# A change to a kernel

A Trainium2 kernel in Tile for eight cores. Each change is traced through the code before it is run; then its result is given, and at the end why.

## The inputs

From the reference program:

~~~python
kernel_name = 'mk_rec_standalone_d1_rec_r8_745814'
_drawn_inputs = setup_float32
def setup_float32(seed: int=0):
    np.random.seed(seed)
    _w = jnp.asarray
    def _rec_inputs():
        import jax
        import jax.numpy as jnp
        _rk = jax.random.key(0)
        r_x0 = -0.000292821 + 1.00034 * jax.random.normal(jax.random.fold_in(_rk, 1), (512, 32, 64), jnp.float32)
        return r_x0
    r_x0 = _rec_inputs()
    def _L0_rec_setup():
        import jax, jax.numpy as jnp
        import numpy as np
        B, M, D = (256, 32, 64)
        SIZES = (128, 128, 128)
        def _cin(x0, Ws, bs):
            h = x0
            outs = []
            n = len(Ws)
            for i in range(n):
                H = h.shape[1]
                Wk = Ws[i].reshape(Ws[i].shape[0], H, M)
                xk = jax.nn.relu(jnp.einsum('bhd,bmd,ohm->bod', h, x0, Wk) + bs[i][None, :, None])
                if i != n - 1:
                    half = xk.shape[1] // 2
                    outs.append(xk[:, :half])
                    h = xk[:, half:]
                else:
                    outs.append(xk)
            return jnp.concatenate([o.sum(axis=-1) for o in outs], axis=1)
        key = jax.random.key(0)
        ks = jax.random.split(key, 7)
        x0 = jax.random.normal(ks[0], (B, M, D), dtype=jnp.float32)
        inp = {'x0': x0}
        prev = M
        for i, s in enumerate(SIZES):
            inp[f'W{i + 1}'] = jax.random.normal(ks[1 + 2 * i], (s, prev * M), dtype=jnp.float32) * 0.05
            inp[f'b{i + 1}'] = jnp.zeros((s,), dtype=jnp.float32)
            prev = s // 2 if i != len(SIZES) - 1 else s
        return inp
    _L0_rec_all = _L0_rec_setup()
    _L0_rec_in = {k: v for k, v in _L0_rec_all.items() if k in ('W1', 'b1', 'W2', 'b2', 'W3', 'b3')}
    del _L0_rec_all
    return {'r_x0': r_x0, 'L0_rec_W1': _L0_rec_in['W1'], 'L0_rec_b1': _L0_rec_in['b1'], 'L0_rec_W2': _L0_rec_in['W2'], 'L0_rec_b2': _L0_rec_in['b2'], 'L0_rec_W3': _L0_rec_in['W3'], 'L0_rec_b3': _L0_rec_in['b3']}
def setup_float32(seed=0):
    import zlib
    import numpy as np
    out = dict(_drawn_inputs(seed))
    spreads = {'L0_rec_b1': (0.0, 0.34), 'L0_rec_b2': (0.0, 0.398), 'L0_rec_b3': (0.0, 0.358)}
    factors = {}
    for name, (base, spread) in spreads.items():
        noise = np.random.default_rng([zlib.crc32(name.encode()), seed]).standard_normal(out[name].shape)
        drawn = base * np.exp(spread * noise) if base else spread * noise
        out[name] = jnp.asarray(drawn.astype(out[name].dtype))
    for name, factor in factors.items():
        out[name] = (out[name] * factor).astype(out[name].dtype)
    return out
def setup_inputs():
    return {k: jnp.asarray(v).astype(jnp.bfloat16) for k, v in setup_float32(0).items()}
~~~

## The kernel

This version passes the check below.

~~~python
import concourse.bass as bass
from concourse import mybir
from concourse.masks import make_identity
BF = mybir.dt.bfloat16
F32 = mybir.dt.float32
ALU = mybir.AluOpType
ACT = mybir.ActivationFunctionType
AX = mybir.AxisListType
NCH = 8
CW = 512
def input_shard_spec():
    return {"r_x0": (("core_a", "core_b", "hbm"), None, None)}
def view(t, off, dims):
    base = t[:]
    return bass.AP(base.tensor, base.offset + off, [list(base.ap[0])] + [list(d) for d in dims])
def kernel(tc, ins, outs):
    nc = tc.nc
    with (
        tc.sbuf_pool(name="const", bufs=1) as cp,
        tc.sbuf_pool(name="bp", bufs=4) as bp,
        tc.sbuf_pool(name="b1p", bufs=3) as b1p,
        tc.sbuf_pool(name="zp", bufs=9) as zp,
        tc.sbuf_pool(name="zgp", bufs=10) as zgp,
        tc.sbuf_pool(name="ap", bufs=3) as ap_,
        tc.psum_pool(name="ps1", bufs=4) as ps1,
        tc.psum_pool(name="ps2", bufs=1) as ps2,
        tc.psum_pool(name="ps3", bufs=1) as ps3,
        tc.psum_pool(name="psb", bufs=2) as psb,
        tc.tile_pool(name="dram", bufs=1, space=bass.MemoryType.DRAM) as dp,
        tc.manual_schedule(),
        nc.allow_low_precision(reason="bf16 operands; sums are fp32 inside, stored at output precision"),
    ):
        body(tc, nc, ins, outs, cp, bp, b1p, zp, zgp, ap_, ps1, ps2, ps3, psb, dp)
def body(tc, nc, ins, outs, cp, bp, b1p, zp, zgp, ap_, ps1, ps2, ps3, psb, dp):
    x, out = ins["r_x0"], outs[0]
    W1, W2, W3 = ins["L0_rec_W1"], ins["L0_rec_W2"], ins["L0_rec_W3"]
    xt = x[:, :, :].rearrange("b m d -> m b d")
    xm = dp.tile([48, 4096], BF, name="xm")
    A1 = cp.tile([128, 4096], BF, name="A1")
    xs0 = cp.tile([32, CW], BF, name="xs0")
    xr0 = cp.tile([128, 2, CW], BF, name="xr0")
    xr1 = cp.tile([128, 2, CW], BF, name="xr1")
    zr = cp.tile([128, 2, CW], BF, name="zr")
    w1 = cp.tile([128, 48, 32], BF, name="w1")
    w2 = cp.tile([128, 4096], BF, name="w2")
    w3 = cp.tile([128, 4096], BF, name="w3")
    braw = cp.tile([128, 3], BF, name="braw")
    bias = cp.tile([128, 3], F32, name="bias")
    ident = cp.tile([128, 128], BF, name="ident")
    id2 = cp.tile([128, 64], BF, name="id2")
    E = cp.tile([128, 4, 128], BF, name="E")
    S = cp.tile([32, 4, 128], BF, name="S")
    I4 = cp.tile([32, 128], BF, name="I4")
    xs = cp.tile([32, CW], BF, name="xs")
    wd = cp.tile([128, 32, 48], BF, name="wd")
    V = cp.tile([128, 20, 32], BF, name="V")
    w1T = cp.tile([128, 5, 128], BF, name="w1T")
    wT = [cp.tile([128, 16, 128], BF, name=f"wT{i}") for i in range(2)]
    acc12 = cp.tile([128, 64], BF, name="acc12")
    acc3 = cp.tile([128, 64], F32, name="acc3")
    acc3b = cp.tile([128, 64], BF, name="acc3b")
    xmf = xm[:, :]
    def bd(v, d=64):
        return v.rearrange("m (b d) -> m b d", d=64)
    def xrows(row, dims, lo, n):
        return bass.AP(xmf.tensor, xmf.offset + row * 4096 + lo, [list(d) for d in dims] + [[1, n]])
    xc0 = xt[:, 0:8]
    nc.scalar.dma_start(out=w1[:, 0:32, :], in_=W1[:, :])
    nc.sync.dma_start(out=bd(xs[:]), in_=xc0)
    nc.sync.dma_start(out=bd(xm[0:32, 0:1024]), in_=xt[:, 0:16])
    nc.scalar.dma_start(out=bd(xs0[0:16, :]), in_=xc0[16:32])
    nc.sync.dma_start(out=bd(xm[32:48, 0:1024]), in_=xt[0:16, 0:16])
    nc.scalar.dma_start(out=bd(xs0[16:32, :]), in_=xc0[0:16])
    nc.sync.dma_start(out=w2[:, 2032:4080], in_=W2[:, :])
    nc.scalar.preload_act_table(ACT.Relu)
    warm = cp.tile([128, CW], BF, name="warm")
    nc.vector.memset(warm[:], 0.0)
    nc.gpsimd.memset(ident[:], 0.0)
    make_identity(nc, ident[:], nomemset=True)
    for i, n in enumerate(("L0_rec_b1", "L0_rec_b2", "L0_rec_b3")):
        nc.gpsimd.dma_start(out=braw[:, i : i + 1], in_=ins[n][:].unsqueeze(1))
    pw = ps2.tile([128, CW], F32, name="p2")
    for _ in range(6):
        nc.tensor.matmul(pw[:], warm[:, 0:128], warm[:], start=True, stop=True)
    nc.vector.tensor_reduce(
        out=id2[:, 0:32], in_=ident[:].rearrange("p (r c) -> p c r", r=4), axis=AX.X, op=ALU.add
    )
    nc.vector.tensor_copy(out=id2[:, 32:64], in_=id2[:, 0:32])
    idb = id2[0:32, :]
    nc.vector.tensor_copy(
        out=S[:].rearrange("p t (g i) -> p t g i", g=4),
        in_=bass.AP(idb.tensor, idb.offset, [list(idb.ap[0]), [4, 4], [1, 4], [1, 32]]),
    )
    nc.vector.tensor_copy(
        out=I4[:].rearrange("p (g i) -> p g i", g=4),
        in_=id2[0:32, 0:32].unsqueeze(1).broadcast_to([32, 4, 32]),
    )
    for r in range(2):
        rs = slice(32 * r, 32 * r + 32)
        src = ident[rs, :]
        src = bass.AP(src.tensor, src.offset + 36 * r, [list(src.ap[0]), [1, 4], [16, 2], [0, 64]])
        dst = E[rs].rearrange("p k (j h) -> p k j h", j=2)
        nc.gpsimd.tensor_copy(out=dst, in_=src)
    A2 = [None] * NCH
    A3 = [None] * NCH
    S12 = [None] * NCH
    B = [None] * NCH
    B1 = [None] * NCH
    P1 = [None] * NCH
    Z1 = [None] * NCH
    pa = psb.tile([128, CW], F32, name="pb")
    nc.tensor.matmul(pa[:], I4[:], xs[:], start=True, stop=True, tile_position=(0, 0))
    pb1 = [ps1.tile([128, CW], F32, name="p1") for _ in range(4)]
    for t in range(4):
        nc.tensor.matmul(pb1[t][:], S[:, t], xs[:], start=True, stop=True, tile_position=(0, 0))
    z = zp.tile([128, 4, CW], BF, name="z")
    b1 = b1p.tile([128, 4, CW], BF, name="b1")
    nc.scalar.copy(out=A1[:, 0:CW], in_=pa[:])
    for t in (2, 3):
        nc.scalar.copy(out=b1[:, t], in_=pb1[t][:])
    nc.gpsimd.tensor_tensor(out=z[:, 3], in0=A1[:, 0:CW], in1=b1[:, 3], op=ALU.mult)
    Z1[0] = z
    nc.vector.tensor_copy(out=w1[:, 32:48, :], in_=w1[:, 0:16, :])
    nc.vector.tensor_copy(out=wd[:, :, 0:32], in_=w1[:, 0:32, :])
    nc.vector.tensor_copy(out=wd[:, :, 32:48], in_=w1[:, 0:32, 0:16])
    nc.vector.tensor_tensor(
        out=V[:, 1:16, :], in0=view(wd, 1, [[1, 15], [49, 32]]), in1=view(w1, 32, [[32, 15], [33, 32]]), op=ALU.add
    )
    nc.vector.tensor_copy(out=V[:, 0, :], in_=view(wd, 0, [[49, 32]]))
    nc.vector.tensor_copy(out=V[:, 16:20, :], in_=view(wd, 16, [[0, 4], [49, 32]]))
    for t in (0, 1):
        nc.vector.tensor_tensor(out=z[:, t], in0=A1[:, 0:CW], in1=pb1[t][:], op=ALU.mult)
    nc.vector.tensor_tensor(out=z[:, 2], in0=A1[:, 0:CW], in1=b1[:, 2], op=ALU.mult)
    nc.vector.tensor_tensor(out=zr[0:32, 0], in0=xs[:], in1=xs0[:], op=ALU.mult)
    pt = psb.tile([128, 1024], BF, name="pb")
    for t in range(5):
        nc.tensor.transpose(
            pt[:, 128 * t : 128 * t + 128], V[:, 4 * t : 4 * t + 4, :].rearrange("p s i -> p (s i)"), ident[:]
        )
    nc.scalar.copy(out=w1T[:], in_=pt[:, 0:640].rearrange("p (t o) -> p t o", o=128))
    def load_l1(c):
        lo = c * CW
        nc.sync.dma_start(out=A1[:, lo : lo + CW], in_=xrows(0, [[0, 4], [4096, 32]], lo, CW))
        b1 = b1p.tile([128, 4, CW], BF, name="b1")
        for t in range(4):
            nc.sync.dma_start(out=b1[:, t], in_=xrows(4 * t, [[4096, 4], [4096, 32]], lo, CW))
        B1[c] = b1
    def load_b(c, hfs=(0, 1)):
        lo = c * CW
        if B[c] is None:
            B[c] = bp.tile([128, 16, CW], BF, name="b")
        for hf in hfs:
            for j in range(2):
                nc.sync.dma_start(
                    out=B[c][64 * j : 64 * j + 64, 8 * hf : 8 * hf + 8],
                    in_=xrows(16 * j + 8 * hf, [[0, 64], [4096, 8]], lo, CW),
                )
    def load_xr(q):
        for xr, row in ((xr0, 0), (xr1, 16)):
            nc.sync.dma_start(out=xr[:, q], in_=xrows(row, [[CW, 4], [4096, 32]], 4 * q * CW, CW))
    def sel_b(c, ks):
        if B[c] is None:
            B[c] = bp.tile([128, 16, CW], BF, name="b")
        for k in ks:
            r, kk = divmod(k, 4)
            rs = slice(32 * r, 32 * r + 32)
            p = psb.tile([128, CW], F32, name="pb")
            nc.tensor.matmul(
                p[:], E[rs, kk], A1[rs, c * CW : (c + 1) * CW], start=True, stop=True, tile_position=(32 * r, 0)
            )
            nc.scalar.copy(out=B[c][:, k], in_=p[:])
    def rem_mm(c):
        g, q = c % 4, c // 4
        P1[c] = ps1.tile([128, CW], F32, name="p1")
        rs = slice(32 * g, 32 * g + 32)
        nc.tensor.matmul(P1[c][:], w1T[rs, 4], zr[rs, q], start=True, stop=False, tile_position=(32 * g, 0))
    def rem(q, cs):
        nc.vector.tensor_tensor(out=zr[:, q], in0=xr0[:, q], in1=xr1[:, q], op=ALU.mult)
        for c in cs:
            rem_mm(c)
    def z1(c):
        lo = c * CW
        z = zp.tile([128, 4, CW], BF, name="z")
        nc.vector.tensor_tensor(
            out=z[:], in0=A1[:, lo : lo + CW].unsqueeze(1).broadcast_to([128, 4, CW]), in1=B1[c][:], op=ALU.mult
        )
        Z1[c] = z
    def l1(c):
        p = P1[c]
        for t in range(4):
            nc.tensor.matmul(p[:], w1T[:, t], Z1[c][:, t], start=False, stop=t == 3)
        a2 = ap_.tile([128, CW], BF, name="a2")
        s12 = ap_.tile([128, CW], BF, name="s12")
        nc.scalar.activation(a2[0:64], p[64:128], ACT.Relu, bias=bias[64:128, 0:1])
        nc.scalar.activation(a2[64:128], p[64:128], ACT.Relu, bias=bias[64:128, 0:1])
        nc.scalar.activation(s12[0:64], p[0:64], ACT.Relu, bias=bias[0:64, 0:1])
        A2[c], S12[c] = a2, s12
    def prods(c, a, npool, order=tuple(range(0, 16, 4))):
        nd = 16 - npool
        zs = []
        for k in range(nd, 16):
            zg = zgp.tile([128, CW], BF, name="zg")
            nc.gpsimd.tensor_tensor(out=zg[:], in0=a[:], in1=B[c][:, k], op=ALU.mult)
            zs.append((k, zg[:]))
        zd = []
        k = 0
        while k < nd:
            n = min(4, nd - k)
            z = zp.tile([128, 4, CW], BF, name="z")
            nc.vector.tensor_tensor(
                out=z[:, 0:n], in0=a[:].unsqueeze(1).broadcast_to([128, n, CW]), in1=B[c][:, k : k + n], op=ALU.mult
            )
            zd += [(k + i, z[:, i]) for i in range(n)]
            k += n
        return zd + zs
    Z2 = [None] * NCH
    Z3 = [None] * NCH
    def l2(c):
        p = ps2.tile([128, CW], F32, name="p2")
        for i, (k, zz) in enumerate(Z2[c]):
            nc.tensor.matmul(p[:], wT[0][:, k], zz, start=i == 0, stop=i == 15)
        a3 = ap_.tile([128, CW], BF, name="a3")
        nc.scalar.activation(a3[0:64], p[64:128], ACT.Relu, bias=bias[64:128, 1:2])
        nc.scalar.activation(a3[64:128], p[64:128], ACT.Relu, bias=bias[64:128, 1:2])
        nc.scalar.activation(S12[c][64:128], p[0:64], ACT.Relu, bias=bias[0:64, 1:2])
        A3[c] = a3
    def l3(c):
        p = ps3.tile([128, CW], F32, name="p3")
        for i, (k, zz) in enumerate(Z3[c]):
            nc.tensor.matmul(p[:], wT[1][:, k], zz, start=i == 0, stop=i == 15)
        r = ap_.tile([128, CW], BF, name="r3")
        for b in range(8):
            nc.scalar.activation(
                r[:, 64 * b : 64 * b + 64], p[:, 64 * b : 64 * b + 64], ACT.Relu,
                bias=bias[:, 2:3], accum_out=acc3[:, 8 * c + b : 8 * c + b + 1],
            )
    def red(c):
        nc.vector.tensor_reduce(
            out=acc12[:, 8 * c : 8 * c + 8], in_=S12[c][:].rearrange("p (b d) -> p b d", d=64), axis=AX.X, op=ALU.add
        )
    def wprep(i, dve):
        w, T = (w2, w3)[i], wT[i]
        if dve:
            nc.vector.tensor_copy(out=w[:, 0:2032], in_=w[:, 2032:4064])
        else:
            nc.gpsimd.tensor_copy(out=w[:, 0:2032], in_=w[:, 2032:4064])
        for hf in range(2):
            pt = psb.tile([128, 1024], BF, name="pb")
            for kk in range(8):
                k = 8 * hf + kk
                nc.tensor.transpose(pt[:, 128 * kk : 128 * kk + 128], w[:, k : k + 32 * 127 + 1 : 32], ident[:])
            dst, src = T[:, 8 * hf : 8 * hf + 8], pt[:].rearrange("p (t o) -> p t o", o=128)
            if dve:
                nc.vector.tensor_copy(out=dst, in_=src)
            else:
                nc.scalar.copy(out=dst, in_=src)
    nc.vector.tensor_copy(out=bias[:], in_=braw[:])
    load_b(0, (1,))
    load_l1(1)
    nc.sync.dma_start(out=bd(xm[0:32, 1024:4096]), in_=xt[:, 16:64])
    nc.sync.dma_start(out=bd(xm[32:48, 1024:4096]), in_=xt[0:16, 16:64])
    load_b(1, (1,))
    load_xr(0)
    nc.sync.dma_start(out=w3[:, 2032:4080], in_=W3[:, :])
    load_l1(2)
    load_b(2)
    sel_b(0, range(0, 3))
    rem_mm(0)
    l1(0)
    wprep(0, True)
    sel_b(0, range(3, 8))
    Z2[0] = prods(0, A2[0], 4)
    z1(1)
    rem(0, (1, 2, 3))
    l1(1)
    sel_b(1, range(0, 8))
    load_l1(3)
    load_xr(1)
    z1(2)
    wprep(1, False)
    every = [cp.tile([48, 8, 256], BF, name="every0"), cp.tile([16, 8, 256], BF, name="every1")]
    fins = [cp.tile([48, 256], BF, name="fin0"), cp.tile([16, 256], BF, name="fin1")]
    def finish(i, lo, n):
        nc.vector.tensor_copy(out=acc3b[:, lo : lo + n], in_=acc3[:, lo : lo + n])
        pf = psb.tile([128, 1024], BF, name="pb")
        nc.tensor.transpose(pf[0:n, 0:128], acc12[:, lo : lo + n], ident[:])
        nc.tensor.transpose(pf[0:n, 128:256], acc3b[:, lo : lo + n], ident[:])
        nc.vector.tensor_copy(out=fins[i][:], in_=pf[0:n, 0:256])
    def send(cc, i):
        inc = cc.remote_dma_broadcast_einops(
            every[i][:], fins[i][:], remote_sem=cc.sems[i], repeat="R p f -> S p R f"
        )
        cc.wait_inc(cc.sems[i], inc, acquire=[every[i][:]])
    def store(i, lo, n):
        nc.sync.dma_start(out=out[:, :].rearrange("(r p) f -> p r f", r=8)[lo : lo + n], in_=every[i][:])
    def period(p):
        if p >= 1:
            Z3[p - 1] = prods(p - 1, A3[p - 1], 3)
        if p < NCH:
            l2(p)
        if p + 3 < NCH:
            z1(p + 3)
        if p + 1 < NCH:
            Z2[p + 1] = prods(p + 1, A2[p + 1], 4)
        if p >= 1:
            red(p - 1)
        if p + 3 < NCH:
            load_b(p + 3)
        if p + 4 < NCH:
            load_l1(p + 4)
        if p + 2 < NCH:
            if p + 2 == 4:
                rem(1, (4, 5, 6, 7))
            l1(p + 2)
        if p >= 1:
            l3(p - 1)
    for p in range(NCH - 1):
        period(p)
    with tc.collective(replica_groups=[list(range(8))], shared_outs=[every[0][:], every[1][:]], sems=2) as cc:
        finish(0, 0, 48)
        send(cc, 0)
        store(0, 0, 48)
        period(NCH - 1)
        Z3[7] = prods(7, A3[7], 3)
        red(7)
        l3(7)
        finish(1, 48, 16)
        send(cc, 1)
        store(1, 48, 16)
~~~

## The check

Each version is built for the chip and then run in the instruction-level simulator with its race detector on. The run must end, and the outputs must be finite and agree with the reference within bounds. A version can fail by a data race, a semaphore race, a deadlock, NaN or inf, wrong values, a read of memory that it has not written, or a refusal by the build. The simulator fills memory that was never written with NaN and refuses most reads of bytes that still belong to an earlier tile. Tile gives a tile its slot at its first write; tiles of one tag take their slots in the order in which the code first writes them, while other ready work may be reordered; a deadlock over slots is found when the kernel is built.

## Change 1, to the kernel above

~~~diff
--- before.py
+++ after.py
@@ -23,23 +23,22 @@
         tc.sbuf_pool(name="zgp", bufs=10) as zgp,
         tc.sbuf_pool(name="ap", bufs=3) as ap_,
         tc.psum_pool(name="ps1", bufs=4) as ps1,
-        tc.psum_pool(name="ps2", bufs=1) as ps2,
-        tc.psum_pool(name="ps3", bufs=1) as ps3,
-        tc.psum_pool(name="psb", bufs=2) as psb,
+        tc.psum_pool(name="psb", bufs=4) as psb,
         tc.tile_pool(name="dram", bufs=1, space=bass.MemoryType.DRAM) as dp,
         tc.manual_schedule(),
         nc.allow_low_precision(reason="bf16 operands; sums are fp32 inside, stored at output precision"),
     ):
-        body(tc, nc, ins, outs, cp, bp, b1p, zp, zgp, ap_, ps1, ps2, ps3, psb, dp)
-def body(tc, nc, ins, outs, cp, bp, b1p, zp, zgp, ap_, ps1, ps2, ps3, psb, dp):
+        body(tc, nc, ins, outs, cp, bp, b1p, zp, zgp, ap_, ps1, psb, dp)
+def body(tc, nc, ins, outs, cp, bp, b1p, zp, zgp, ap_, ps1, psb, dp):
     x, out = ins["r_x0"], outs[0]
     W1, W2, W3 = ins["L0_rec_W1"], ins["L0_rec_W2"], ins["L0_rec_W3"]
     xt = x[:, :, :].rearrange("b m d -> m b d")
     xm = dp.tile([48, 4096], BF, name="xm")
     A1 = cp.tile([128, 4096], BF, name="A1")
-    xs0 = cp.tile([32, CW], BF, name="xs0")
+    xr01 = cp.tile([32, 2, CW], BF, name="xr01")
     xr0 = cp.tile([128, 2, CW], BF, name="xr0")
     xr1 = cp.tile([128, 2, CW], BF, name="xr1")
+    zr01 = cp.tile([32, 2, CW], BF, name="zr01")
     zr = cp.tile([128, 2, CW], BF, name="zr")
     w1 = cp.tile([128, 48, 32], BF, name="w1")
     w2 = cp.tile([128, 4096], BF, name="w2")
@@ -48,10 +47,11 @@
     bias = cp.tile([128, 3], F32, name="bias")
     ident = cp.tile([128, 128], BF, name="ident")
     id2 = cp.tile([128, 64], BF, name="id2")
-    E = cp.tile([128, 4, 128], BF, name="E")
-    S = cp.tile([32, 4, 128], BF, name="S")
-    I4 = cp.tile([32, 128], BF, name="I4")
-    xs = cp.tile([32, CW], BF, name="xs")
+    E = cp.tile([128, 8, 128], BF, name="E")
+    S = cp.tile([128, 4, 128], BF, name="S")
+    I4 = cp.tile([128, 128], BF, name="I4")
+    xs = cp.tile([128, CW], BF, name="xs")
+    warm = cp.tile([128, CW], BF, name="warm")
     wd = cp.tile([128, 32, 48], BF, name="wd")
     V = cp.tile([128, 20, 32], BF, name="V")
     w1T = cp.tile([128, 5, 128], BF, name="w1T")
@@ -64,43 +64,6 @@
         return v.rearrange("m (b d) -> m b d", d=64)
     def xrows(row, dims, lo, n):
         return bass.AP(xmf.tensor, xmf.offset + row * 4096 + lo, [list(d) for d in dims] + [[1, n]])
-    xc0 = xt[:, 0:8]
-    nc.scalar.dma_start(out=w1[:, 0:32, :], in_=W1[:, :])
-    nc.sync.dma_start(out=bd(xs[:]), in_=xc0)
-    nc.sync.dma_start(out=bd(xm[0:32, 0:1024]), in_=xt[:, 0:16])
-    nc.scalar.dma_start(out=bd(xs0[0:16, :]), in_=xc0[16:32])
-    nc.sync.dma_start(out=bd(xm[32:48, 0:1024]), in_=xt[0:16, 0:16])
-    nc.scalar.dma_start(out=bd(xs0[16:32, :]), in_=xc0[0:16])
-    nc.sync.dma_start(out=w2[:, 2032:4080], in_=W2[:, :])
-    nc.scalar.preload_act_table(ACT.Relu)
-    warm = cp.tile([128, CW], BF, name="warm")
-    nc.vector.memset(warm[:], 0.0)
-    nc.gpsimd.memset(ident[:], 0.0)
-    make_identity(nc, ident[:], nomemset=True)
-    for i, n in enumerate(("L0_rec_b1", "L0_rec_b2", "L0_rec_b3")):
-        nc.gpsimd.dma_start(out=braw[:, i : i + 1], in_=ins[n][:].unsqueeze(1))
-    pw = ps2.tile([128, CW], F32, name="p2")
-    for _ in range(6):
-        nc.tensor.matmul(pw[:], warm[:, 0:128], warm[:], start=True, stop=True)
-    nc.vector.tensor_reduce(
-        out=id2[:, 0:32], in_=ident[:].rearrange("p (r c) -> p c r", r=4), axis=AX.X, op=ALU.add
-    )
-    nc.vector.tensor_copy(out=id2[:, 32:64], in_=id2[:, 0:32])
-    idb = id2[0:32, :]
-    nc.vector.tensor_copy(
-        out=S[:].rearrange("p t (g i) -> p t g i", g=4),
-        in_=bass.AP(idb.tensor, idb.offset, [list(idb.ap[0]), [4, 4], [1, 4], [1, 32]]),
-    )
-    nc.vector.tensor_copy(
-        out=I4[:].rearrange("p (g i) -> p g i", g=4),
-        in_=id2[0:32, 0:32].unsqueeze(1).broadcast_to([32, 4, 32]),
-    )
-    for r in range(2):
-        rs = slice(32 * r, 32 * r + 32)
-        src = ident[rs, :]
-        src = bass.AP(src.tensor, src.offset + 36 * r, [list(src.ap[0]), [1, 4], [16, 2], [0, 64]])
-        dst = E[rs].rearrange("p k (j h) -> p k j h", j=2)
-        nc.gpsimd.tensor_copy(out=dst, in_=src)
     A2 = [None] * NCH
     A3 = [None] * NCH
     S12 = [None] * NCH
@@ -108,36 +71,12 @@
     B1 = [None] * NCH
     P1 = [None] * NCH
     Z1 = [None] * NCH
-    pa = psb.tile([128, CW], F32, name="pb")
-    nc.tensor.matmul(pa[:], I4[:], xs[:], start=True, stop=True, tile_position=(0, 0))
-    pb1 = [ps1.tile([128, CW], F32, name="p1") for _ in range(4)]
-    for t in range(4):
-        nc.tensor.matmul(pb1[t][:], S[:, t], xs[:], start=True, stop=True, tile_position=(0, 0))
-    z = zp.tile([128, 4, CW], BF, name="z")
-    b1 = b1p.tile([128, 4, CW], BF, name="b1")
-    nc.scalar.copy(out=A1[:, 0:CW], in_=pa[:])
-    for t in (2, 3):
-        nc.scalar.copy(out=b1[:, t], in_=pb1[t][:])
-    nc.gpsimd.tensor_tensor(out=z[:, 3], in0=A1[:, 0:CW], in1=b1[:, 3], op=ALU.mult)
-    Z1[0] = z
-    nc.vector.tensor_copy(out=w1[:, 32:48, :], in_=w1[:, 0:16, :])
-    nc.vector.tensor_copy(out=wd[:, :, 0:32], in_=w1[:, 0:32, :])
-    nc.vector.tensor_copy(out=wd[:, :, 32:48], in_=w1[:, 0:32, 0:16])
-    nc.vector.tensor_tensor(
-        out=V[:, 1:16, :], in0=view(wd, 1, [[1, 15], [49, 32]]), in1=view(w1, 32, [[32, 15], [33, 32]]), op=ALU.add
-    )
-    nc.vector.tensor_copy(out=V[:, 0, :], in_=view(wd, 0, [[49, 32]]))
-    nc.vector.tensor_copy(out=V[:, 16:20, :], in_=view(wd, 16, [[0, 4], [49, 32]]))
-    for t in (0, 1):
-        nc.vector.tensor_tensor(out=z[:, t], in0=A1[:, 0:CW], in1=pb1[t][:], op=ALU.mult)
-    nc.vector.tensor_tensor(out=z[:, 2], in0=A1[:, 0:CW], in1=b1[:, 2], op=ALU.mult)
-    nc.vector.tensor_tensor(out=zr[0:32, 0], in0=xs[:], in1=xs0[:], op=ALU.mult)
-    pt = psb.tile([128, 1024], BF, name="pb")
-    for t in range(5):
-        nc.tensor.transpose(
-            pt[:, 128 * t : 128 * t + 128], V[:, 4 * t : 4 * t + 4, :].rearrange("p s i -> p (s i)"), ident[:]
-        )
-    nc.scalar.copy(out=w1T[:], in_=pt[:, 0:640].rearrange("p (t o) -> p t o", o=128))
+    Z2 = [None] * NCH
+    Z3 = [None] * NCH
+    def stage_x(lo, hi):
+        b = slice(lo // 64, hi // 64)
+        nc.sync.dma_start(out=bd(xm[0:32, lo:hi]), in_=xt[:, b])
+        nc.sync.dma_start(out=bd(xm[32:48, lo:hi]), in_=xt[0:16, b])
     def load_l1(c):
         lo = c * CW
         nc.sync.dma_start(out=A1[:, lo : lo + CW], in_=xrows(0, [[0, 4], [4096, 32]], lo, CW))
@@ -155,29 +94,28 @@
                     out=B[c][64 * j : 64 * j + 64, 8 * hf : 8 * hf + 8],
                     in_=xrows(16 * j + 8 * hf, [[0, 64], [4096, 8]], lo, CW),
                 )
-    def load_xr(q):
-        for xr, row in ((xr0, 0), (xr1, 16)):
-            nc.sync.dma_start(out=xr[:, q], in_=xrows(row, [[CW, 4], [4096, 32]], 4 * q * CW, CW))
     def sel_b(c, ks):
-        if B[c] is None:
-            B[c] = bp.tile([128, 16, CW], BF, name="b")
         for k in ks:
-            r, kk = divmod(k, 4)
-            rs = slice(32 * r, 32 * r + 32)
             p = psb.tile([128, CW], F32, name="pb")
-            nc.tensor.matmul(
-                p[:], E[rs, kk], A1[rs, c * CW : (c + 1) * CW], start=True, stop=True, tile_position=(32 * r, 0)
-            )
+            nc.tensor.matmul(p[:], E[:, k], A1[:, c * CW : (c + 1) * CW], start=True, stop=True)
             nc.scalar.copy(out=B[c][:, k], in_=p[:])
-    def rem_mm(c):
-        g, q = c % 4, c // 4
+    def rem_mm(c, g, zz):
         P1[c] = ps1.tile([128, CW], F32, name="p1")
         rs = slice(32 * g, 32 * g + 32)
-        nc.tensor.matmul(P1[c][:], w1T[rs, 4], zr[rs, q], start=True, stop=False, tile_position=(32 * g, 0))
-    def rem(q, cs):
-        nc.vector.tensor_tensor(out=zr[:, q], in0=xr0[:, q], in1=xr1[:, q], op=ALU.mult)
-        for c in cs:
-            rem_mm(c)
+        nc.tensor.matmul(P1[c][:], w1T[rs, 4], zz, start=True, stop=False, tile_position=(32 * g, 0))
+    def rem01(c):
+        nc.vector.tensor_tensor(
+            out=zr01[:, c], in0=A1[0:32, c * CW : (c + 1) * CW], in1=xr01[:, c], op=ALU.mult
+        )
+    def load_xr(q, c, n):
+        for xr, row in ((xr0, 0), (xr1, 16)):
+            nc.sync.dma_start(out=xr[0 : 32 * n, q], in_=xrows(row, [[CW, n], [4096, 32]], c * CW, CW))
+    def rem(q, c, n):
+        nc.vector.tensor_tensor(
+            out=zr[0 : 32 * n, q], in0=xr0[0 : 32 * n, q], in1=xr1[0 : 32 * n, q], op=ALU.mult
+        )
+        for g in range(n):
+            rem_mm(c + g, g, zr[32 * g : 32 * g + 32, q])
     def z1(c):
         lo = c * CW
         z = zp.tile([128, 4, CW], BF, name="z")
@@ -190,44 +128,48 @@
         for t in range(4):
             nc.tensor.matmul(p[:], w1T[:, t], Z1[c][:, t], start=False, stop=t == 3)
         a2 = ap_.tile([128, CW], BF, name="a2")
-        s12 = ap_.tile([128, CW], BF, name="s12")
         nc.scalar.activation(a2[0:64], p[64:128], ACT.Relu, bias=bias[64:128, 0:1])
         nc.scalar.activation(a2[64:128], p[64:128], ACT.Relu, bias=bias[64:128, 0:1])
-        nc.scalar.activation(s12[0:64], p[0:64], ACT.Relu, bias=bias[0:64, 0:1])
-        A2[c], S12[c] = a2, s12
-    def prods(c, a, npool, order=tuple(range(0, 16, 4))):
+        A2[c] = a2
+    def s1(c):
+        s12 = ap_.tile([128, CW], BF, name="s12")
+        nc.scalar.activation(s12[0:64], P1[c][0:64], ACT.Relu, bias=bias[0:64, 0:1])
+        S12[c] = s12
+    def prod_v(c, a, ks):
+        n, k = len(ks), ks[0]
+        z = zp.tile([128, 4, CW], BF, name="z")
+        nc.vector.tensor_tensor(
+            out=z[:, 0:n], in0=a[:].unsqueeze(1).broadcast_to([128, n, CW]), in1=B[c][:, k : k + n], op=ALU.mult
+        )
+        return [(k + i, z[:, i]) for i in range(n)]
+    def prod_g(c, a, k):
+        zg = zgp.tile([128, CW], BF, name="zg")
+        nc.gpsimd.tensor_tensor(out=zg[:], in0=a[:], in1=B[c][:, k], op=ALU.mult)
+        return [(k, zg[:])]
+    def prods(c, a, npool):
         nd = 16 - npool
-        zs = []
+        zs, zd = [], []
         for k in range(nd, 16):
-            zg = zgp.tile([128, CW], BF, name="zg")
-            nc.gpsimd.tensor_tensor(out=zg[:], in0=a[:], in1=B[c][:, k], op=ALU.mult)
-            zs.append((k, zg[:]))
-        zd = []
-        k = 0
-        while k < nd:
-            n = min(4, nd - k)
-            z = zp.tile([128, 4, CW], BF, name="z")
-            nc.vector.tensor_tensor(
-                out=z[:, 0:n], in0=a[:].unsqueeze(1).broadcast_to([128, n, CW]), in1=B[c][:, k : k + n], op=ALU.mult
-            )
-            zd += [(k + i, z[:, i]) for i in range(n)]
-            k += n
+            zs += prod_g(c, a, k)
+        for k in range(0, nd, 4):
+            zd += prod_v(c, a, range(k, min(k + 4, nd)))
         return zd + zs
-    Z2 = [None] * NCH
-    Z3 = [None] * NCH
-    def l2(c):
-        p = ps2.tile([128, CW], F32, name="p2")
-        for i, (k, zz) in enumerate(Z2[c]):
-            nc.tensor.matmul(p[:], wT[0][:, k], zz, start=i == 0, stop=i == 15)
+    def macs(p, w, zz, between):
+        for i, (k, z) in enumerate(zz):
+            nc.tensor.matmul(p[:], wT[w][:, k], z, start=i == 0, stop=i == 15)
+            if i in between:
+                between[i]()
+    def l2(c, between={}):
+        p = psb.tile([128, CW], F32, name="pb")
+        macs(p, 0, Z2[c], between)
         a3 = ap_.tile([128, CW], BF, name="a3")
         nc.scalar.activation(a3[0:64], p[64:128], ACT.Relu, bias=bias[64:128, 1:2])
         nc.scalar.activation(a3[64:128], p[64:128], ACT.Relu, bias=bias[64:128, 1:2])
         nc.scalar.activation(S12[c][64:128], p[0:64], ACT.Relu, bias=bias[0:64, 1:2])
         A3[c] = a3
-    def l3(c):
-        p = ps3.tile([128, CW], F32, name="p3")
-        for i, (k, zz) in enumerate(Z3[c]):
-            nc.tensor.matmul(p[:], wT[1][:, k], zz, start=i == 0, stop=i == 15)
+    def l3(c, between={}):
+        p = psb.tile([128, CW], F32, name="pb")
+        macs(p, 1, Z3[c], between)
         r = ap_.tile([128, CW], BF, name="r3")
         for b in range(8):
             nc.scalar.activation(
@@ -238,46 +180,124 @@
         nc.vector.tensor_reduce(
             out=acc12[:, 8 * c : 8 * c + 8], in_=S12[c][:].rearrange("p (b d) -> p b d", d=64), axis=AX.X, op=ALU.add
         )
-    def wprep(i, dve):
-        w, T = (w2, w3)[i], wT[i]
-        if dve:
-            nc.vector.tensor_copy(out=w[:, 0:2032], in_=w[:, 2032:4064])
-        else:
-            nc.gpsimd.tensor_copy(out=w[:, 0:2032], in_=w[:, 2032:4064])
-        for hf in range(2):
-            pt = psb.tile([128, 1024], BF, name="pb")
-            for kk in range(8):
-                k = 8 * hf + kk
-                nc.tensor.transpose(pt[:, 128 * kk : 128 * kk + 128], w[:, k : k + 32 * 127 + 1 : 32], ident[:])
-            dst, src = T[:, 8 * hf : 8 * hf + 8], pt[:].rearrange("p (t o) -> p t o", o=128)
-            if dve:
-                nc.vector.tensor_copy(out=dst, in_=src)
-            else:
-                nc.scalar.copy(out=dst, in_=src)
-    nc.vector.tensor_copy(out=bias[:], in_=braw[:])
+    def wtrans(i, hf):
+        w = (w2, w3)[i]
+        pt = psb.tile([128, 1024], BF, name="pb")
+        for kk in range(8):
+            k = 8 * hf + kk
+            nc.tensor.transpose(pt[:, 128 * kk : 128 * kk + 128], w[:, k : k + 32 * 127 + 1 : 32], ident[:])
+        return pt
+    def wcopy(i, hf, pt, eng):
+        eng(out=wT[i][:, 8 * hf : 8 * hf + 8], in_=pt[:].rearrange("p (t o) -> p t o", o=128))
+    nc.scalar.dma_start(out=w1[:, 0:32, :], in_=W1[:, :])
+    nc.sync.dma_start(out=bd(xs[0:32, :]), in_=xt[:, 0:8])
+    stage_x(0, 1024)
+    nc.scalar.preload_act_table(ACT.Relu)
+    nc.sync.dma_start(out=w2[:, 2032:4080], in_=W2[:, :])
+    nc.sync.dma_start(out=xr01[:].rearrange("p c n -> p (c n)"), in_=xrows(16, [[4096, 32]], 0, 1024))
+    load_l1(1)
     load_b(0, (1,))
-    load_l1(1)
-    nc.sync.dma_start(out=bd(xm[0:32, 1024:4096]), in_=xt[:, 16:64])
-    nc.sync.dma_start(out=bd(xm[32:48, 1024:4096]), in_=xt[0:16, 16:64])
+    stage_x(1024, 2048)
     load_b(1, (1,))
-    load_xr(0)
     nc.sync.dma_start(out=w3[:, 2032:4080], in_=W3[:, :])
     load_l1(2)
-    load_b(2)
+    load_xr(0, 2, 2)
+    load_b(2, (1,))
+    load_l1(3)
+    stage_x(2048, 4096)
+    nc.vector.memset(warm[:], 0.0)
+    nc.gpsimd.memset(ident[:], 0.0)
+    make_identity(nc, ident[:], nomemset=True)
+    nc.vector.memset(xs[32:64, :], 0.0)
+    nc.vector.memset(xs[64:128, :], 0.0)
+    nc.vector.memset(S[:], 0.0)
+    nc.vector.memset(I4[:], 0.0)
+    for i, n in enumerate(("L0_rec_b1", "L0_rec_b2", "L0_rec_b3")):
+        nc.gpsimd.dma_start(out=braw[:, i : i + 1], in_=ins[n][:].unsqueeze(1))
+    pw = psb.tile([128, CW], F32, name="pb")
+    for _ in range(6):
+        nc.tensor.matmul(pw[:], warm[:, 0:128], warm[:], start=True, stop=True)
+    nc.vector.tensor_reduce(
+        out=id2[:, 0:32], in_=ident[:].rearrange("p (r c) -> p c r", r=4), axis=AX.X, op=ALU.add
+    )
+    nc.vector.tensor_copy(out=id2[:, 32:64], in_=id2[:, 0:32])
+    idb = id2[0:32, :]
+    nc.vector.tensor_copy(
+        out=I4[0:32].rearrange("p (g i) -> p g i", g=4),
+        in_=id2[0:32, 0:32].unsqueeze(1).broadcast_to([32, 4, 32]),
+    )
+    nc.vector.tensor_copy(
+        out=S[0:32].rearrange("p t (g i) -> p t g i", g=4),
+        in_=bass.AP(idb.tensor, idb.offset, [list(idb.ap[0]), [4, 4], [1, 4], [1, 32]]),
+    )
+    nc.gpsimd.memset(E[:], 0.0)
+    src = ident[0:32, :]
+    src = bass.AP(src.tensor, src.offset, [list(src.ap[0]), [1, 8], [16, 2], [0, 64]])
+    nc.gpsimd.tensor_copy(out=E[0:32].rearrange("p k (j h) -> p k j h", j=2), in_=src)
+    pa = psb.tile([128, CW], F32, name="pb")
+    nc.tensor.matmul(pa[:], I4[:], xs[:], start=True, stop=True)
+    pb1 = [ps1.tile([128, CW], F32, name="p1") for _ in range(4)]
+    for t in range(4):
+        nc.tensor.matmul(pb1[t][:], S[:, t], xs[:], start=True, stop=True)
+    z = zp.tile([128, 4, CW], BF, name="z")
+    b1 = b1p.tile([128, 4, CW], BF, name="b1")
+    nc.scalar.copy(out=A1[:, 0:CW], in_=pa[:])
+    for t in (2, 3):
+        nc.scalar.copy(out=b1[:, t], in_=pb1[t][:])
+    Z1[0] = z
+    nc.vector.tensor_copy(out=w1[:, 32:48, :], in_=w1[:, 0:16, :])
+    nc.vector.tensor_copy(out=wd[:, :, 0:32], in_=w1[:, 0:32, :])
+    nc.vector.tensor_copy(out=wd[:, :, 32:48], in_=w1[:, 0:32, 0:16])
+    nc.vector.tensor_tensor(
+        out=V[:, 1:16, :], in0=view(wd, 1, [[1, 15], [49, 32]]), in1=view(w1, 32, [[32, 15], [33, 32]]), op=ALU.add
+    )
+    nc.vector.tensor_copy(out=V[:, 0, :], in_=view(wd, 0, [[49, 32]]))
+    nc.vector.tensor_copy(out=V[:, 16:20, :], in_=view(wd, 16, [[0, 4], [49, 32]]))
+    for t in (0, 1):
+        nc.vector.tensor_tensor(out=z[:, t], in0=A1[:, 0:CW], in1=pb1[t][:], op=ALU.mult)
+    nc.vector.tensor_tensor(
+        out=z[:, 2:4], in0=A1[:, 0:CW].unsqueeze(1).broadcast_to([128, 2, CW]), in1=b1[:, 2:4], op=ALU.mult
+    )
+    rem01(0)
+    nc.vector.tensor_copy(out=bias[:], in_=braw[:])
+    pt = psb.tile([128, 1024], BF, name="pb")
+    for t in range(5):
+        nc.tensor.transpose(
+            pt[:, 128 * t : 128 * t + 128], V[:, 4 * t : 4 * t + 4, :].rearrange("p s i -> p (s i)"), ident[:]
+        )
+    nc.scalar.copy(out=w1T[:], in_=pt[:, 0:640].rearrange("p (t o) -> p t o", o=128))
+    nc.gpsimd.tensor_copy(out=w2[:, 0:2032], in_=w2[:, 2032:4064])
     sel_b(0, range(0, 3))
-    rem_mm(0)
+    rem_mm(0, 0, zr01[:, 0])
     l1(0)
-    wprep(0, True)
-    sel_b(0, range(3, 8))
-    Z2[0] = prods(0, A2[0], 4)
+    rem01(1)
     z1(1)
-    rem(0, (1, 2, 3))
+    pt0 = wtrans(0, 0)
+    sel_b(0, range(3, 4))
+    wcopy(0, 0, pt0, nc.vector.tensor_copy)
+    pt1 = wtrans(0, 1)
+    zA = prod_v(0, A2[0], range(0, 4))
+    wcopy(0, 1, pt1, nc.vector.tensor_copy)
+    rem_mm(1, 0, zr01[:, 1])
+    sel_b(0, range(4, 6))
     l1(1)
-    sel_b(1, range(0, 8))
-    load_l1(3)
-    load_xr(1)
-    z1(2)
-    wprep(1, False)
+    sel_b(0, range(6, 8))
+    s1(0)
+    zC = prod_v(0, A2[0], range(8, 12))
+    zB = prod_v(0, A2[0], range(4, 8))
+    zD = prod_v(0, A2[0], range(12, 13))
+    zP = sum((prod_g(0, A2[0], k) for k in range(13, 16)), [])
+    Z2[0] = zA + zC + zB + zD + zP
+    l2(0, {4: lambda: sel_b(1, (0,)), 7: lambda: sel_b(1, (1,)), 10: lambda: sel_b(1, (2,)), 12: lambda: sel_b(1, (3,))})
+    s1(1)
+    sel_b(1, range(4, 8))
+    zP = sum((prod_g(1, A2[1], k) for k in range(13, 16)), [])
+    zC = prod_v(1, A2[1], range(8, 12))
+    zA = prod_v(1, A2[1], range(0, 4))
+    zD = prod_v(1, A2[1], range(12, 13))
+    nc.vector.tensor_copy(out=w3[:, 0:2032], in_=w3[:, 2032:4064])
+    zB = prod_v(1, A2[1], range(4, 8))
+    Z2[1] = zC + zA + zD + zB + zP
     every = [cp.tile([48, 8, 256], BF, name="every0"), cp.tile([16, 8, 256], BF, name="every1")]
     fins = [cp.tile([48, 256], BF, name="fin0"), cp.tile([16, 256], BF, name="fin1")]
     def finish(i, lo, n):
@@ -293,28 +313,37 @@
         cc.wait_inc(cc.sems[i], inc, acquire=[every[i][:]])
     def store(i, lo, n):
         nc.sync.dma_start(out=out[:, :].rearrange("(r p) f -> p r f", r=8)[lo : lo + n], in_=every[i][:])
+    def w3prep():
+        pt0 = wtrans(1, 0)
+        wcopy(1, 0, pt0, nc.scalar.copy)
+        pt1 = wtrans(1, 1)
+        wcopy(1, 1, pt1, nc.vector.tensor_copy)
     def period(p):
-        if p >= 1:
-            Z3[p - 1] = prods(p - 1, A3[p - 1], 3)
-        if p < NCH:
-            l2(p)
-        if p + 3 < NCH:
-            z1(p + 3)
+        if p == 1:
+            rem(0, 2, 2)
+            z1(2)
+        Z3[p - 1] = prods(p - 1, A3[p - 1], 4)
+        if p == 3:
+            rem(1, 4, 4)
+        if p + 1 < NCH:
+            l1(p + 1)
+            s1(p + 1)
+        l2(p, {11: w3prep} if p == 1 else {})
+        if p == 1:
+            sel_b(2, range(8))
         if p + 1 < NCH:
             Z2[p + 1] = prods(p + 1, A2[p + 1], 4)
-        if p >= 1:
-            red(p - 1)
+        if p + 2 < NCH:
+            z1(p + 2)
+        red(p - 1)
+        if p + 2 < NCH:
+            load_b(p + 2)
+        if p == 1:
+            load_xr(1, 4, 4)
         if p + 3 < NCH:
-            load_b(p + 3)
-        if p + 4 < NCH:
-            load_l1(p + 4)
-        if p + 2 < NCH:
-            if p + 2 == 4:
-                rem(1, (4, 5, 6, 7))
-            l1(p + 2)
-        if p >= 1:
-            l3(p - 1)
-    for p in range(NCH - 1):
+            load_l1(p + 3)
+        l3(p - 1)
+    for p in range(1, NCH - 1):
         period(p)
     with tc.collective(replica_groups=[list(range(8))], shared_outs=[every[0][:], every[1][:]], sems=2) as cc:
         finish(0, 0, 48)
~~~

### Trace

1. The hunks in order.
- Pools: `ps2` and `ps3` go, and `psb` grows to 4. The unprinted head of that list is unchanged, so `b1p` stays `bufs=3` and `zp` stays 9.
- Constants: `xr01` and `zr01` are added. `E`, `S`, `I4` and `xs` grow to 128 partitions, and `warm` moves.
- The early load and compute block is removed, to reappear later.
- Helpers: `stage_x` and `rem01` are new. `sel_b`, `rem_mm`, `load_xr` and `rem` are rewritten.
- `l1` is split into `l1` and `s1`. `prods` is split, and `macs` gains `between`.
- `wprep` becomes `wtrans` and `wcopy`.
- The prologue is reordered: all early loads now stand first, `load_l1(1)`, `load_l1(2)` and `load_l1(3)` among them. Chunk 0's compute follows.
- `period` is reordered and runs from p = 1.

2. PSUM space. `ps1` holds 4 tiles of [128,512] fp32, which is 2 KiB each. `psb` holds 4 tiles of 2 KiB, since [128,1024] bf16 is also 2 KiB. That makes 8 banks, exactly the eight that the Trainium skill's PSUM page gives. It fits.

3. Full-height selection. Does K = 128 read unwritten rows? `xs[0:32]` comes from the DMA, and 32:64 and 64:128 from memsets. `S`, `I4` and `E` are zeroed whole before rows 0:32 are filled. `E[m,k,64j+h]` is 1 at m = k+16j, so `B[c][:,k]` receives rows k and k+16, as `load_b` would give. `A1` is finite on all 128 rows. Closed for k = 0..7.

4. Remainder products. `xr01` takes rows 16..47 of `xm`, columns 0..1023, all staged by `stage_x(0, 1024)`. `rem01(1)` multiplies `A1[0:32, 512:1024]` by `xr01[:,1]`. `load_xr(0,2,2)` takes columns 1024..2047, staged by `stage_x(1024, 2048)`, and fills 64 partitions. `rem(0,2,2)` reads just those 64. `load_xr(1,4,4)` fills all 128 for chunks 4..7. Values match.

5. `B` tiles. `sel_b` no longer allocates. `load_b(0,(1,))`, `load_b(1,(1,))` and `load_b(2,(1,))` create the tiles and fill k = 8..15, and `sel_b` fills 0..7 before the products of chunks 0, 1 and 2. `load_b(3)` in period 1 is the fourth of 4 slots. `load_b(4)` takes `B[0]`'s slot after `Z3[0]`.

6. `ps1`. The four `pb1` tiles come first and `P1[0..3]` reuse them. `P1[4..7]` are written at p = 3, after `l1(3)` and `s1(3)` at p = 2. No reader is left behind.

7. `psb` during `l2(0)`. Its accumulator is held while four `sel_b(1, ...)` tiles are written inside the loop at i = 4, 7, 10 and 12. Does the fourth need the accumulator's slot? Each earlier select tile is released by its own `nc.scalar.copy`, which precedes the next select, and slots come from a free pool, so three slots circulate. `w3prep` inside `l2(1)` needs only two. The interleaved matmuls write other banks, so a `start=True` there does not clear the accumulator's bits.

8. `zp`. The order is `Z1[0]`, `z1(1)`, `zA`, `zC`, `zB`, `zD`, then chunk 1's `zC`, `zA`, `zD` (nine). Chunk 1's `zB` is tenth and reuses `Z1[0]`'s slot after `l1(0)`. From p = 2 there are seven per period. The third `Z2[p+1]` tile reuses the slot of `Z1[p+1]`, consumed by `l1(p+1)` earlier in that period. `zg` makes 3+3, then 8 per period in 10 slots. These close.

9. `b1p`, tag `b1`, 3 slots. How many tiles are first written before one is freed? `load_l1` does `b1 = b1p.tile([128, 4, CW], BF, name="b1")` and writes it from the sync queue. The new prologue calls `load_l1(1)`, `load_l1(2)` and `load_l1(3)` before chunk 0's code, which has its own `b1 = b1p.tile(...)` of the same tag. In code order the first writes are `B1[1]` in slot 0, `B1[2]` in slot 1, `B1[3]` in slot 2, then chunk 0's `nc.scalar.copy(out=b1[:, t], in_=pb1[t][:])` as the fourth. In the passing code chunk 0's tile came first and `load_l1(3)` stood after `z1(1)`, so three sufficed.

10. Who can free a slot for that fourth tile? `B1[1]`'s only reader is `z1(1)` on VectorE, `B1[2]`'s is `z1(2)` in period 1, and `B1[3]`'s is `z1(3)`. `z1(1)` is written after `rem01(1)`, so after VectorE's `z[:, 2:4]` product, which reads chunk 0's `b1[:, 2:4]`. The Trainium skill's PSUM page has the VectorE queue as strict FIFO. So the ScalarE copy waits for `z1(1)`, `z1(1)` queues behind the `z[:, 2:4]` product, and that product waits for the ScalarE copy.

11. Could reordering open the cycle? `z1(1)` needs only `A1[:, 512:1024]`, `B1[1]` and a free `z` slot, so a scheduler free to pull it ahead of the blocked product would escape. The body runs under `tc.manual_schedule()`, which points to each engine keeping the written order. How strictly it does so is not printed.

12. The rest. `s1(p+1)` needs the slot of `S12[p-2]`, reduced in period p-1. `w3`'s low half is copied before `wtrans(1, 0)`. The collective's tail changes little beyond `period(7)`, where every indexed call is guarded.

13. Weighing. Values, coverage and PSUM hold. The one fault is four `b1` tiles over three slots, with the first release behind a consumer of the fourth. In written order it is a certain cycle, which the build would report before anything runs. The remaining doubt is whether `z1(1)` may be moved forward. The forecast is a deadlock.

Verdict before the run: it deadlocks (chance of passing: 30 in 100).

### Result

The version deadlocked.

~~~text
concourse.bass_interp.DeadlockException: Deadlock detected!
Tile b1_226 (needed by I-228, InstTensorCopy from kernel.py::246) is waiting for a slot of tag 'b1' (without tag= or offset=, a tile's tag is its name) of pool 'b1p' (bufs=3); all of that tag's slots are held by b1_157, b1_172, b1_183.
If the tiles on a line above must be live at the same time, raise bufs= for their tag or give some of them another tag.
Core 0, ins I-229, InstTensorCopy from kernel.py::246 deadlocked waiting for instruction I-228, InstTensorCopy from kernel.py::246 to start in instruction I-229
Core 0, ins I-238, InstTensorTensor from kernel.py::258 deadlocked waiting for instruction I-228, InstTensorCopy from kernel.py::246 to complete in instruction I-238
Core 0, ins I-238, InstTensorTensor from kernel.py::258 deadlocked waiting for instruction I-229, InstTensorCopy from kernel.py::246 to complete in instruction I-238
Core 0, ins I-239, InstTensorTensor from kernel.py::107 deadlocked waiting for instruction I-238, InstTensorTensor from kernel.py::258 to start in instruction I-239
Core 0, ins I-240, InstTensorCopy from kernel.py::262 deadlocked waiting for instruction I-239, InstTensorTensor from kernel.py::107 to start in instruction I-240
Core 0, ins I-247, InstTensorCopy from kernel.py::268 deadlocked waiting for instruction I-229, InstTensorCopy from kernel.py::246 to start in instruction I-247
Core 0, ins I-251, InstTensorCopy from kernel.py::101 deadlocked waiting for instruction I-247, InstTensorCopy from kernel.py::268 to start in instruction I-251
Core 0, ins I-254, InstTensorCopy from kernel.py::101 deadlocked waiting for instruction I-251, InstTensorCopy from kernel.py::101 to start in instruction I-254
Core 0, ins I-257, InstTensorCopy from kernel.py::101 deadlocked waiting for instruction I-254, InstTensorCopy from kernel.py::101 to start in instruction I-257
Core 0, ins I-259, InstMatmult from kernel.py::105 deadlocked waiting for instruction
~~~

## Trying a fix

Steps 9 and 10 found this: `b1_226` is chunk 0's tile, `b1_157`, `b1_172` and `b1_183` are `B1[1]` to `B1[3]`, and I-228 blocks I-238. The hoisted `load_l1(3)` fills the third slot; moving only it behind `z1(1)` restores a slot without more SBUF.

~~~diff
--- before.py
+++ after.py
@@ -204,5 +204,4 @@
     load_xr(0, 2, 2)
     load_b(2, (1,))
-    load_l1(3)
     stage_x(2048, 4096)
     nc.vector.memset(warm[:], 0.0)
@@ -273,4 +272,5 @@
     rem01(1)
     z1(1)
+    load_l1(3)
     pt0 = wtrans(0, 0)
     sel_b(0, range(3, 4))
~~~

First writes become `B1[1]`, `B1[2]`, chunk 0, `B1[3]`, over three slots. The fourth waits only for chunk 0's products or `z1(1)`, neither of which needs it. Its columns are staged by `stage_x(1024, 2048)`, and `z1(3)` reads it in period 1. Space is unchanged. Recounts of `z`, `zg`, `pb`, `p1` and `b` find no second cycle, though a fault behind the first remains possible. Chance of passing: 86 in 100.

The patched version passed the check.

The run confirms that moving `load_l1(3)` alone cures the cycle and that no second fault stops the check; the patched version was not run on a chip. It adds no other order. The move gives up a part of the hoist: that load now stands behind `stage_x(2048, 4096)` and waits for a released slot. Raising `b1p` to `bufs=4` would keep its place for 4 KiB more per partition, but no run tested that.

## Why change 1 failed

Rule, from the message and the kernel's `bufs=3`: the tiles of a tag take their slots in the order of their first writes, and one beyond the count needs a release that does not itself wait for that tile. Before the change chunk 0's tile was the first of tag `b1`, and `load_l1(3)` stood after `z1(1)`, so the fourth tile always had a release ahead of it.

On a chip. The build stops while the instructions are being ordered, so no program exists and nothing reaches a chip.

The trace in hindsight. The forecast was right, and steps 9 and 10 decided it.

Step 12 is false in "where every indexed call is guarded": in the new `period`, `prods(p - 1, ...)`, `l2(p, ...)`, `red(p - 1)` and `l3(p - 1)` carry no guard. At p = 7 their indices are 6 and 7, within `NCH = 8`, so the conclusion stands.

Smaller statements in steps 1, 5 and 8 are also false, and none of them touches the verdict. Step 1 says that `E` grows to 128 partitions, but it already had 128 and grows from 4 to 8 planes; `macs` is a new helper, and it is `l2` and `l3` that gain `between`. It also says that all early loads now stand first, but the three `braw` loads stand after `make_identity`. Step 5 says that `sel_b` fills 0..7 before the products of chunk 0, but `zA` is written before `sel_b(0, range(4, 6))`; it reads only planes 0..3, which are filled by then. Step 8's seven `z` tiles per period hold for p = 2 to 5 only (six at p = 6, three at p = 7), and its eight `zg` tiles hold up to p = 6 (four at p = 7).

Step 11 left open how strictly `tc.manual_schedule()` keeps order. The deadlock shows that `z1(1)` was not pulled ahead of the blocked product. The patched version passed, so the counts of the other tags in steps 5 to 8 reached no second deadlock.

To carry over. When loads are hoisted above other code that allocates from the same tag, list that tag's first writes in the new order against `bufs=`, and check that at least one of the held slots is released by readers that do not themselves wait, through their engine's order or through their data, for the tile that needs the slot.
